# A change to a kernel

A Trainium2 kernel in raw Bass. Each change is traced through the code before it is run; then its result is given, and at the end why.

## The inputs

From the reference program:

~~~python
kernel_name = 'mk_adaln_attn_ffn_d1_seqx_r4_40bc87'
~~~

The reference program's inputs, by name, type and shape:

~~~text
x: float32 [64, 64, 1024]
cond_128: float32 [64, 128]
fside_S_0: float32 [64]
L0_cond_W0: float32 [128, 128]
L0_cond_b0: float32 [128]
L0_cond_W1: float32 [128, 128]
L0_cond_b1: float32 [128]
L0_cond_W2: float32 [128, 8]
L0_cond_b2: float32 [8]
L0_cond_weight: float32 [8, 64, 64, 1]
L0_cond_bias_k: float32 [8, 64]
L0_attn_Wq: float32 [1024, 32, 32]
L0_attn_bq: float32 [32, 32]
L0_attn_Wk: float32 [1024, 32, 1]
L0_attn_bk: float32 [32, 1]
L0_attn_Wv: float32 [1024, 32, 1]
L0_attn_bv: float32 [32, 1]
L0_cond2_weight: float32 [64, 16, 9]
L0_cond2_c_weight: float32 [64, 128]
L0_ffn_packed_weight: uint8 [512, 1024]
L0_ffn_scale: float32 []
L0_ffn_zero_point: float32 []
L0_ffn_bias: float32 [1024]
~~~

## The kernel

This version passes the check below. Parts that the changes do not touch are left out, as marked.

~~~python
import concourse.bass as bass
from concourse import mybir
from contextlib import ExitStack
F32 = mybir.dt.float32
F32R = mybir.dt.float32r
I32 = mybir.dt.int32
U8 = mybir.dt.uint8
U16 = mybir.dt.uint16
ALU = mybir.AluOpType
ACT = mybir.ActivationFunctionType
AX = mybir.AxisListType
P = 128
B, S, D = 64, 64, 1024
DH, NH = 32, 32
KE = 8
R = D // P
G, CG = 4, 16
TAPS, PAD = 9, 4
UB = 4
TU = 2
UT = UB * S
TN = UB // TU
NU = B // UB
NT = NU * TU
SLOTS = 16
SLICES = P // KE
W3 = 3 * DH
MW = P + 1
HALF = D // 2
ZLIM = 1000.0
NXT = 3
NXN = 3
NZ = 12
NP = NU + 1
Z_EARLY = (1, 3, 5)
HALVES = ((0, 512), (512, 1024))
LAST = ((0, 512), (512, 768), (768, 1024))
AT = {}
NCOLS = 0
for _name, _n in (("cond", B), ("w0", P), ("w1", P), ("w2", KE), ("b0", 1), ("b1", 1), ("cbias", G), ("scale", 1), ("zero", 1), ("own", 4), ("b2", KE), ("mixb", P), ("brow", W3), ("ctx", G * CG)):
    AT[_name] = slice(NCOLS, NCOLS + _n)
    NCOLS += _n
def block_program(nc, xt_in, xc_in, cols, mix_w, wq, wvk, conv_w, packed_t, xn_in, bias_in, out):
    ctx = ExitStack()
    with ctx:
        def sb(name, shape, dt=F32):
            return ctx.enter_context(nc.sbuf_tensor(name, shape, dt))
        def ps(name):
            return ctx.enter_context(nc.psum_tensor(name, [P, 512], F32))
        def sem(name):
            return ctx.enter_context(nc.semaphore(name))
# ... lines 52 to 57 left out
        c_lo = sb("c_lo", [P, UB, G, MW], F32R)
        w3 = sb("w3", [P, R, W3])
        z_own = sb("z_own", [P, NZ - 4, TU, W3])
        qkv_bias = sb("qkv_bias", [P, TU, W3])
        top_own = sb("top_own", [P, 2, TU, DH])
        prob = sb("prob", [P, TU, DH, DH])
        num = sb("num", [P, TU, DH])
        qkv_sb = sb("qkv_sb", [P, 2, TU, W3])
        col_sb = sb("col_sb", [P, W3])
        k_max = sb("k_max", [P, TU])
        k_min = sb("k_min", [P, TU])
# ... lines 69 to 83 left out
        rest_lo = sb("rest_lo", [P, P], F32R)
        ident = sb("ident", [P, P])
        ones = sb("ones", [P, P])
        cols_sb = sb("cols_sb", [P, NCOLS])
        cond_sb, w0_sb, w1_sb, w2_sb, b0_sb, b1_sb, cbias_sb, sc, zero, own, b2_all, mixb_all, brow_all, ctx_all = (
            cols_sb[:, at] for at in AT.values())
        b2_sb = b2_all[0:B, :]
        mixb_sb = mixb_all[0:KE, :]
        brow_sb = brow_all[0:NH, :]
        att = sb("att", [B, 2, KE])
        att_s = sb("att_s", [B, 3])
        mix_bias = sb("mix_bias", [P, NT])
        u_bias = sb("u_bias", [P, G, B])
        cbs = sb("cbs", [P, G])
        zp = sb("zp", [P, 5])
        zi = sb("zi", [P, 1], I32)
        flag = sb("flag", [1, 2], I32)
        bias3 = sb("bias3", [P, W3])
        early = u_sb[:, :, :].rearrange("p i t -> p (i t)")
        ctx_sb = early[:, 0:G * P].rearrange("p (g r c) -> p g r c", g=G, r=R)
        att_r = early[0:B, G * P:G * P + P].rearrange("b (q k) -> b q k", k=KE)
        h_sb = early[:, 5 * P:6 * P].rearrange("p (n b) -> p n b", n=2)
        att_t = early[:, 6 * P:8 * P].rearrange("p (s b) -> p s b", s=4)
        wq_home = [xt[:, 1, :, :].rearrange("p r t -> p (r t)")] + [xn[:, c, :, :].rearrange("p t l -> p (t l)") for c in range(3)]
        def wq_at(r):
            return wq_home[r // 2][:, r % 2 * D:r % 2 * D + D]
        def wq_piece(n):
            return (n, (0, DH)) if n < R - 1 else (R - 1, ((0, DH // 2), (DH // 2, DH))[n - R + 1])
        z_late = low4[:, :, :].rearrange("p r q -> p (r q)").bitcast(F32)[:, 0:4 * TU * W3].rearrange("p (a t w) -> p a t w", a=4, t=TU)
        wvk_home = prob[:, 1, 0:16, :].rearrange("p (r q) e -> p r (q e)", r=R)
        mixw = prob[:, 0, 0:8, :].rearrange("p d e -> p (d e)").rearrange("p (q i) -> p q i", i=S)
        p_f = [ps("p_f0"), ps("p_f1")]
        p_conv = [ps("p_conv0"), ps("p_conv1")]
        p_ut = [ps("p_ut0"), ps("p_ut1")]
        p_sm = [ps("p_sm0"), ps("p_sm1")]
        p_mixed = p_ut + p_f
        def mixed_ps():
            return p_sm[0][:, 0:TU * W3].rearrange("p (t w) -> p t w", t=TU)
        def qkv(a):
            return qkv_sb[:, a % 2, :, :]
        def z_ps(a):
            return (p_f[1] if a in Z_EARLY else p_sm[1])[:, 0:TU * W3]
        def z_sb(a):
            return z_own[:, a % NZ, :, :] if a % NZ < NZ - 4 else z_late[:, a % NZ - NZ + 4, :, :]
        def top(a):
            return top_own[:, a % 2, :, :]
        def o_val(k):
            return o_sb[:, (k // TU) % 2, k % TU, :]
        col_ps = p_sm[1][:, 4 * W3:5 * W3]
        o_dram = nc.dram_tensor("o_dram", [NU, CG, UB * G, DH], F32).ap()
        s_small = sem("s_small")
        s_mw = sem("s_mw")
        s_wq = [sem(f"s_wq{i}") for i in range(9)]
        s_wvk = sem("s_wvk")
        s_w3vk = sem("s_w3vk")
        s_cw = sem("s_cw")
        s_ctx = sem("s_ctx")
        s_pk = sem("s_pk")
        s_x = [sem(f"s_xt{i}") for i in range(NXT)]
        s_xn = [sem(f"s_xn{i}") for i in range(NXN)]
        s_bias = sem("s_bias")
        s_xc = [sem(f"s_xcl{i}") for i in range(2)]
        s_out = [sem(f"s_out{i}") for i in range(NXN)]
        s_ow = sem("s_ow")
        s_oc = [sem(f"s_oc{i}") for i in range(2)]
        s_oc_first = [sem(f"s_oc_first{t}") for t in range(TU)]
        s_ident = sem("s_ident")
        s_ones = sem("s_ones")
        s_cwh = sem("s_cwh")
        s_cwl = sem("s_cwl")
        s_pe0 = sem("s_pe0")
        s_act0 = sem("s_act0")
        s_att = sem("s_att")
        s_mixb = sem("s_mixb")
        s_b3 = sem("s_b3")
        s_mixed = sem("s_mixed")
        s_mixt = sem("s_mixt")
        s_mixz = sem("s_mixz")
        s_w3 = sem("s_w3")
        s_col = sem("s_col")
        s_colc = sem("s_colc")
        s_zp = sem("s_zp")
        s_cbs = sem("s_cbs")
        s_flag = sem("s_flag")
        s_rest = sem("s_rest")
        s_nib = sem("s_nib")
        s_wf = sem("s_wf")
        s_cb = sem("s_cb")
        s_ub = sem("s_ub")
        s_z = sem("s_z")
        s_zc = sem("s_zc")
        s_mix = sem("s_mix")
        s_qb = sem("s_qb")
        s_qkv = sem("s_qkv")
        s_top = sem("s_top")
        s_score = sem("s_score")
        s_sub = sem("s_sub")
        s_subp = sem("s_subp")
        s_exp = sem("s_exp")
        s_den = sem("s_den")
# ... lines 184 to 202 left out
        Z_AT = {7: 1, 8: 2, 9: 3, 10: 4, 11: 6, 12: 7, 13: 9, 14: 10, 15: 11}
        def unit_at(d):
            return [v for v in Z_AT if Z_AT[v] == d][0]
        def unit_of(p):
            return max(p - 1, 0)
        def batches(p):
            return range(TN * p, TN * p + TN) if p < TU else range(UB)
        def added(p, g):
            n = G * p + g + 1
            return 3 * n if p < TU else 6 * G + n - G * TU if p == TU else 7 * G + 3 * (n - G * 3)
        def lowered(p, g):
            return G * p + g + 1 if p < TU else G * p + g - 1
        def rows_of(v, p, g):
            n = batches(p)
            return v[:, n[0]:n[-1] + 1, g, :]
        def parts(k):
            return LAST if k == NT - 1 else HALVES
        def ffn_ps(k, n):
            at, end = parts(k)[n]
            return (p_f[0], p_f[1], p_conv[0])[n][:, 0:end - at]
        def columns(v, p):
            return v[:, 0:len(batches(p)) * P]
        def ut_view(v, p, g):
            n = batches(p)
            return v[:, unit_of(p) % 2, :, n[0] * S:n[-1] * S + S].rearrange("p r (n g c) -> p g n r c", n=len(n), g=G)[:, g, :, :, :]
        def weights(nibble, half):
            return w_ffn[:, :, 512 * half:512 * half + 512].rearrange("p r (q e) -> p r q e", e=2)[:, :, :, nibble]
        @block.sync
        def _(eng):
            def load_x(u):
                if u == 1:
                    eng.wait_ge(s_w3, 2)
                if u >= NXT:
                    eng.wait_ge(s_z, u - NXT + 1)
                eng.dma_start(xt[:, u % NXT, :, :], xt_in[u]).then_inc(s_x[u % NXT], 16)
            def load_n(u):
                if u < NXN:
                    eng.wait_ge(s_w3, (4, 6, 9)[u])
                if u >= NXN:
                    eng.wait_ge(s_out[u % NXN], 32 * (u // NXN))
                eng.dma_start(xn[:, u % NXN, :, :], xn_in[u].rearrange("t p l -> p t l")).then_inc(s_xn[u % NXN], 16)
            def load_c(u):
                if u >= 2:
                    eng.wait_ge(s_cl, lowered(u - 1, G - 1))
                if u == 3:
                    eng.wait_ge(s_cl1, 2)
                eng.dma_start(xc[:, u % 2, :, :, :], xc_in[u]).then_inc(s_xc[u % 2], 16)
            def store(k):
                u, t = k // TU, k % TU
                eng.wait_ge(s_res, 2 * k + 2)
                eng.dma_start(out[u, t], xn[:, u % NXN, t, :]).then_inc(s_out[u % NXN], 16)
            def save_o(a, t):
                eng.wait_ge(s_o, TU * a + t + 1)
                eng.dma_start(o_dram[a, :, t * TN * G:(t + 1) * TN * G, :].rearrange("c k d -> k c d"), o_sb[:, a % 2, t, :]).then_inc(s_ow, 16)
            def spread_first(t):
                eng.wait_ge(s_ow, 16 * (t + 1))
                eng.dma_start(o_c[:, 0, t * TN:(t + 1) * TN, :, :].rearrange("p n g d -> p (n g d)"),
                              o_dram[0, :, t * TN * G:(t + 1) * TN * G, :].rearrange("c k d -> c (k d)").unsqueeze(0).broadcast_to([R, CG, TN * G * DH])).then_inc(s_oc_first[t], 16)
            def spread_o(a):
                eng.wait_ge(s_ow, 32 * (a + 1))
                if a >= 2:
                    eng.wait_ge(s_add, added(a - 1, G - 1))
                if a == 3:
                    eng.wait_ge(s_edge, 2)
                eng.dma_start(o_c[:, a % 2, :, :, :].rearrange("p n g d -> p (n g d)"),
                              o_dram[a].rearrange("c k d -> c (k d)").unsqueeze(0).broadcast_to([R, CG, UB * G * DH])).then_inc(s_oc[a % 2], 16)
            def load_bias():
                eng.dma_start(bias_n[:, :], bias_in).then_inc(s_bias, 16)
            def load_packed():
                eng.dma_start(packed[:, :, :], packed_t).then_inc(s_pk, 16)
            def load_conv_weights():
                eng.dma_start(cw[:, :, :, :], conv_w).then_inc(s_cw, 16)
            def load_wq(n):
                r, d = wq_piece(n)
                eng.dma_start(wq_at(r)[:, d[0] * NH:d[1] * NH], wq[:, r, d[0] * NH:d[1] * NH]).then_inc(s_wq[n], 16)
            def load_wvk():
                eng.dma_start(wvk_home, wvk).then_inc(s_wvk, 16)
            eng.dma_start(cols_sb[:, :], cols).then_inc(s_small, 16)
            load_wq(0)
            load_wq(1)
            load_wvk()
            load_wq(2)
            load_wq(3)
            load_x(0)
            load_wq(4)
            load_wq(5)
            load_wq(6)
            load_wq(7)
            load_wq(8)
            load_x(1)
            load_x(2)
            load_packed()
            load_conv_weights()
            load_c(0)
            load_x(3)
            load_x(4)
            load_c(1)
            load_x(5)
            load_n(0)
            save_o(0, 0)
            spread_first(0)
            load_bias()
            save_o(0, 1)
            spread_first(1)
            load_x(6)
            save_o(1, 0)
            save_o(1, 1)
            spread_o(1)
            load_n(1)
            load_c(2)
            load_x(7)
            save_o(2, 0)
            save_o(2, 1)
            load_n(2)
            spread_o(2)
            store(0)
            load_x(8)
            load_c(3)
            save_o(3, 0)
# ... lines 322 to 328 left out
            load_n(3)
            load_x(9)
            save_o(4, 1)
            spread_o(4)
# ... lines 333 to 335 left out
            for i in range(5, NU + 2):
# ... lines 337 to 340 left out
                if i - 3 in Z_AT.values() and unit_at(i - 3) + 2 < NU:
                    load_x(unit_at(i - 3) + 2)
                if i < NU:
                    spread_o(i)
# ... lines 345 to 349 left out
                if i < NU:
                    load_n(i)
            for n, (at, end) in enumerate(LAST):
                eng.wait_ge(s_res, 2 * NT - 1 + n)
                eng.dma_start(out[NU - 1, TU - 1, :, at:end], xn[:, (NU - 1) % NXN, TU - 1, at:end]).then_inc(s_out[(NU - 1) % NXN], 16)
            for n in range(NXN):
                eng.wait_ge(s_out[n], 32 * len(range(n, NU, NXN)) + (32 if n == (NU - 1) % NXN else 0))
        @block.gpsimd
        def _(eng):
            eng.memset(ident[:, :], 0.0).then_inc(s_ident, 1)
            eng.wait_ge(s_ident, 1)
            eng.affine_select(out=ident[:, :], in_=ident[:, :], compare_op=ALU.not_equal, fill=1.0,
                              base=0, pattern=[[-1, P]], channel_multiplier=1).then_inc(s_ident, 1)
            eng.memset(ones[:, :], 1.0).then_inc(s_ones, 1)
            eng.memset(mix_t[:, :, :, :], 0.0).then_inc(s_mixz, 1)
            eng.wait_ge(s_small, 16)
            eng.tensor_copy(ctx_sb[:, :, :, :], ctx_all.rearrange("p (g c) -> p g c", g=G).unsqueeze(2).broadcast_to([P, G, R, CG])).then_inc(s_ctx, 1)
            eng.tensor_scalar(cbs[:, :], cbias_sb, sc, None, ALU.mult).then_inc(s_cbs, 1)
            eng.tensor_scalar(zp[:, 1:2], zero, ZLIM, -ZLIM, ALU.min, ALU.max).then_inc(s_zp, 1)
            eng.wait_ge(s_zp, 1)
# ... lines 370 to 373 left out
            eng.tensor_tensor(zp[:, 3:4], zp[:, 2:3], zero, ALU.subtract).then_inc(s_zp, 1)
            eng.tensor_scalar(zp[:, 4:5], zp[:, 2:3], -1.0, None, ALU.mult).then_inc(s_zp, 1)
            eng.wait_ge(s_zp, 4)
            rest = zp[:, 3:4].broadcast_to([P, P])
# ... lines 378 to 380 left out
            def add_o(p, g):
# ... lines 382 to 386 left out
                if g == 0:
                    eng.wait_ge(s_xc[b % 2], 16 * (b // 2 + 1))
                    if b == 0:
                        eng.wait_ge(s_oc_first[p], 16)
                    else:
                        eng.wait_ge(s_oc[b % 2], 16 * ((b + 1) // 2))
                eng.tensor_tensor(x4[:, :, :, 0:3], x4[:, :, :, 0:3], o.unsqueeze(3).broadcast_to([P, n, DH, 3]), ALU.add).then_inc(s_add, 1)
# ... lines 394 to 399 left out
            def c_low(p, g):
                eng.wait_ge(s_ch, G * p + g + 1)
                if p >= TU:
                    eng.wait_ge(s_conv, G * (p - 1) + g + 1)
                eng.tensor_tensor(rows_of(c_lo, p, g), rows_of(xc[:, unit_of(p) % 2, :, :, :], p, g),
                                  rows_of(c_hi, p, g).bitcast(F32), ALU.subtract).then_inc(s_cl, 1)
            def x_bias(k):
                u = k // TU
                if k % TU == 0 and u:
                    eng.wait_ge(s_add, added(u + 1, G - 1))
                eng.wait_ge(s_xn[u % NXN], 16 * (u // NXN + 1))
                if k == 0:
                    eng.wait_ge(s_bias, 16)
                x = xn[:, u % NXN, k % TU, :]
                eng.tensor_tensor(x, x, bias_n[:, :], ALU.add).then_inc(s_xb, 1)
            def x_o(k):
                u, t = k // TU, k % TU
                eng.wait_ge(s_xb, k + 1)
                eng.wait_ge(s_o, k + 1)
                runs = xn[:, u % NXN, t, :].rearrange("p (d e) -> p d e", d=DH)
                eng.tensor_tensor(runs, runs, o_val(k).unsqueeze(2).broadcast_to([P, DH, D // DH]), ALU.add).then_inc(s_xo, 1)
            def subtract(a, t):
                eng.wait_ge(s_score, TU * a + t + 1)
                eng.wait_ge(s_top, 5 * a + 5)
                eng.tensor_tensor(prob[:, t, :, :], prob[:, t, :, :], top(a)[:, t, :].unsqueeze(2).broadcast_to([P, DH, DH]), ALU.subtract).then_inc(s_subp, 1)
            def split_conv_weights():
                eng.wait_ge(s_cw, 16)
                eng.tensor_copy(cw_hi[:, :, :, :], cw[:, :, :, :]).then_inc(s_cwh, 1)
                eng.wait_ge(s_cwh, 1)
                eng.tensor_tensor(cw_lo[:, :, :, :], cw[:, :, :, :], cw_hi[:, :, :, :].bitcast(F32), ALU.subtract).then_inc(s_cwl, 1)
# ... lines 430 to 475 left out
            add_o(4, 0)
            add_o(4, 1)
            c_low(4, 0)
            add_o(4, 2)
            c_low(4, 1)
            add_o(4, 3)
            c_low(4, 2)
            c_low(4, 3)
            x_bias(6)
            x_o(6)
            x_bias(7)
            x_o(7)
            for p in range(5, NP):
                add_o(p, 0)
                add_o(p, 1)
                c_low(p, 0)
                add_o(p, 2)
                c_low(p, 1)
                add_o(p, 3)
                c_low(p, 2)
                c_low(p, 3)
                x_bias(TU * unit_of(p))
                x_bias(TU * unit_of(p) + 1)
                x_o(TU * unit_of(p))
                x_o(TU * unit_of(p) + 1)
        @block.scalar
        def _(eng):
            eng.dma_start(mixw, mix_w).then_inc(s_mw, 16)
            for n, bias in enumerate((b0_sb, b1_sb)):
                eng.wait_ge(s_pe0, n + 1)
                eng.activation(h_sb[:, n, :], p_sm[0][:, 64 * n:64 * n + 64], ACT.Gelu, bias=bias).then_inc(s_act0, 1)
            eng.wait_ge(s_att, 2)
            eng.activation(att[:, 1, :], att[:, 0, :], ACT.Exp, scale=-1.0, bias=att_s[:, 0:1], accum_out=att_s[:, 1:2]).then_inc(s_act0, 1)
            eng.wait_ge(s_wvk, 16)
            eng.activation(w3[:, :, DH:W3], wvk_home, ACT.Copy).then_inc(s_w3vk, 1)
            for j in range(4):
                eng.wait_ge(s_mixed, j + 1)
                if j == 0:
                    eng.wait_ge(s_mixz, 1)
                for h in range(2):
                    rows = slice(h * S, h * S + S)
                    eng.activation(mix_t[rows, :, h, CG * j:CG * j + CG].rearrange("p t s -> p s t"),
                                   p_mixed[j][rows, :].rearrange("p (s t) -> p s t", t=NT), ACT.Copy).then_inc(s_mixt, 1)
            def convert_weights(half, part):
                eng.wait_ge(s_nib, half + 1)
                eng.wait_ge(s_zp, 5)
                eng.activation(weights(half, part), (low4, packed)[half][:, :, 256 * part:256 * part + 256], ACT.Identity, bias=zp[:, 4:5]).then_inc(s_wf, 1)
            def z_copy(a):
                eng.wait_ge(s_z, a + 1)
                if a >= NZ:
                    eng.wait_ge(s_mix, a - NZ + 1)
                if a == 0:
                    for t in range(TU):
                        ins = eng.activation(z_sb(0)[:, t, :], p_conv[t][:, 0:W3], ACT.Copy)
                    ins.then_inc(s_zc, 1)
                else:
                    eng.activation(z_sb(a).rearrange("p t w -> p (t w)"), z_ps(a), ACT.Copy).then_inc(s_zc, 1)
            def exp(a, t):
                if 0 < TU * a + t < 2 * TU:
                    eng.wait_ge(s_subp, TU * a + t)
                else:
                    eng.wait_ge(s_sub, 1 if a == 0 else TU * (a - 2) + t + 2)
                flat = prob[:, t, :, :].rearrange("p d e -> p (d e)")
                eng.activation(flat, flat, ACT.Exp, scale=float(DH) ** -0.5).then_inc(s_exp, 1)
            def c_high(p, g):
                eng.wait_ge(s_add, added(p, g))
                if p == TU and g == 0:
                    eng.wait_ge(s_edge, 2)
                if p >= TU:
                    eng.wait_ge(s_conv, G * (p - 1) + g + 1)
                eng.activation(rows_of(c_hi, p, g), rows_of(xc[:, unit_of(p) % 2, :, :, :], p, g), ACT.Copy).then_inc(s_ch, 1)
            def u_copy(p, g):
                eng.wait_ge(s_conv, G * p + g + 1)
                if G * p + g >= 2:
                    eng.wait_ge(s_ut, G * p + g - 1)
                else:
                    eng.wait_ge(s_ub, G)
                for i, n in enumerate(batches(p)):
                    bat = UB * unit_of(p) + n
                    ins = eng.activation(u_sb[:, g % 2, i * P:(i + 1) * P], p_conv[g % 2][:, i * P:(i + 1) * P], ACT.Identity,
                                         bias=u_bias[:, g, bat:bat + 1], scale=sc)
                ins.then_inc(s_u, 1)
            def u_high(p, g):
                eng.wait_ge(s_ut, G * p + g + 1)
                b = unit_of(p)
                if b >= 2:
                    eng.wait_ge(s_f, 4 * (b - 1))
                eng.activation(ut_view(u_hi, p, g), columns(p_ut[g % 2], p).rearrange("p (n r c) -> p n r c", n=len(batches(p)), r=R), ACT.Copy).then_inc(s_uh, 1)
            def bias_of_u():
                eng.wait_ge(s_cb, 1)
                eng.wait_ge(s_cbs, 1)
                for g in range(G):
                    eng.activation(u_bias[:, g, :], p_ut[0][:, B * g:B * g + B], ACT.Identity, bias=cbs[:, g:g + 1], scale=sc).then_inc(s_ub, 1)
            z_copy(0)
            convert_weights(0, 0)
# ... lines 571 to 668 left out
                u_copy(p, 3)
                u_high(p, 2)
                u_high(p, 3)
                if a + 1 < NU:
                    exp(a + 1, 0)
        @block.vector
        def _(eng):
            def logits():
                eng.wait_ge(s_small, 16)
                eng.wait_ge(s_pe0, 3)
                eng.scalar_tensor_tensor(out=att[:, 0, :], in0=p_sm[0][0:B, 128:128 + KE], scalar=-1.0, in1=b2_sb, op0=ALU.mult, op1=ALU.subtract).then_inc(s_att, 1)
                eng.wait_ge(s_att, 1)
                eng.tensor_reduce(att_s[:, 0:1], att[:, 0, :], AX.X, ALU.min).then_inc(s_att, 1)
            def normal():
                eng.wait_ge(s_act0, 3)
                eng.reciprocal(att_s[:, 2:3], att_s[:, 1:2]).then_inc(s_att, 1)
                eng.wait_ge(s_att, 3)
                eng.tensor_scalar(att_r[:, :, :], att[:, 1, :].unsqueeze(1).broadcast_to([B, SLICES, KE]), att_s[:, 2:3], None, ALU.mult).then_inc(s_att, 1)
            def slices():
                eng.wait_ge(s_pe0, 4)
                eng.tensor_tensor(att_t[:, :, :], p_sm[0][:, 192:192 + B].unsqueeze(1).broadcast_to([P, 4, B]),
                                  own.unsqueeze(2).broadcast_to([P, 4, B]), ALU.mult).then_inc(s_att, 1)
            def sum_heads(n):
                r, d = wq_piece(n)
                eng.wait_ge(s_wq[n], 16)
                eng.tensor_reduce(w3[:, r, d[0]:d[1]], wq_at(r)[:, d[0] * NH:d[1] * NH].rearrange("p (d h) -> p d h", h=NH),
                                  AX.X, ALU.add).then_inc(s_w3, 1)
            def keep_bias():
                eng.wait_ge(s_pe0, 5)
                eng.tensor_copy(bias3[:, :], p_sm[1][:, 0:W3]).then_inc(s_b3, 1)
            def keep_mix_bias():
                eng.wait_ge(s_pe0, 6)
                for h in range(2):
                    eng.tensor_copy(mix_bias[h * S:h * S + S, :], p_sm[0][h * S:h * S + S, 256 + h:256 + B:2]).then_inc(s_mixb, 1)
            def mark_inexact():
                eng.wait_ge(s_zp, 4)
                eng.tensor_scalar(flag[0:1, 0:1], zp[0:1, 3:4], 0.0, None, ALU.not_equal).then_inc(s_flag, 1)
            logits()
            sum_heads(0)
            normal()
            slices()
            sum_heads(1)
            mark_inexact()
            sum_heads(2)
            keep_bias()
            keep_mix_bias()
            sum_heads(3)
            sum_heads(4)
            sum_heads(5)
            sum_heads(6)
            sum_heads(7)
            sum_heads(8)
            def down(v):
                return v.unsqueeze(2).broadcast_to([P, DH, DH])
            def along(v):
                return v.unsqueeze(1).broadcast_to([P, DH, DH])
            def bias_of_qkv(a):
                for t in range(TU):
                    eng.scalar_tensor_tensor(out=qkv_bias[:, t, :], in0=col_sb[:, :], scalar=mix_bias[:, TU * a + t:TU * a + t + 1],
                                             in1=bias3[:, :], op0=ALU.mult, op1=ALU.add).then_inc(s_qb, 1)
            def softmax_top(a):
                eng.wait_ge(s_mix, a + 1)
                if a:
                    bias_of_qkv(a)
                eng.wait_ge(s_qb, TU * (a + 1))
                eng.tensor_tensor(qkv(a), mixed_ps(), qkv_bias[:, :, :], ALU.add).then_inc(s_qkv, 1)
                q, k = qkv(a)[:, :, 0:DH], qkv(a)[:, :, 2 * DH:W3]
                eng.wait_ge(s_qkv, a + 1)
                for dst, op in ((k_max, ALU.max), (k_min, ALU.min)):
                    eng.tensor_reduce(dst[:, :], k, AX.X, op).then_inc(s_top, 1)
                for n, (dst, src) in enumerate(((top(a), k_max), (top2[:, :, :], k_min))):
                    eng.wait_ge(s_top, 5 * a + n + 1)
                    eng.tensor_tensor(dst, q, src[:, :].unsqueeze(2).broadcast_to([P, TU, DH]), ALU.mult).then_inc(s_top, 1)
                eng.wait_ge(s_top, 5 * a + 4)
                eng.tensor_tensor(top(a), top(a), top2[:, :, :], ALU.max).then_inc(s_top, 1)
            def score(a, t):
                if a:
                    eng.wait_ge(s_num, TU * (a - 1) + t + 1)
                eng.tensor_tensor(prob[:, t, :, :], down(qkv(a)[:, t, 0:DH]), along(qkv(a)[:, t, 2 * DH:W3]), ALU.mult).then_inc(s_score, 1)
            def subtract(a, t):
                eng.wait_ge(s_score, TU * a + t + 1)
                eng.wait_ge(s_top, 5 * a + 5)
                eng.tensor_tensor(prob[:, t, :, :], prob[:, t, :, :], down(top(a)[:, t, :]), ALU.subtract).then_inc(s_sub, 1)
            def sum_exp(a, t):
                eng.wait_ge(s_exp, TU * a + t + 1)
                eng.tensor_reduce(den[:, t, :], prob[:, t, :, :], AX.X, ALU.add).then_inc(s_den, 1)
            def times_v(a, t):
                eng.wait_ge(s_den, TU * a + t + 1)
                eng.tensor_tensor(prob[:, t, :, :], prob[:, t, :, :], along(qkv(a)[:, t, DH:2 * DH]), ALU.mult).then_inc(s_pv, 1)
            def sum_v(a, t):
                eng.wait_ge(s_pv, TU * a + t + 1)
                eng.tensor_reduce(num[:, t, :], prob[:, t, :, :], AX.X, ALU.add).then_inc(s_num, 1)
            def divide(a, t):
                k = TU * a + t
                eng.reciprocal(rden[:, t, :], den[:, t, :]).then_inc(s_rden, 1)
                eng.wait_ge(s_num, k + 1)
                eng.wait_ge(s_rden, k + 1)
                if a >= 2:
                    eng.wait_ge(s_xo, TU * (a - 1))
                    eng.wait_ge(s_ow, 32 * (a - 1))
                eng.tensor_tensor(o_val(k), num[:, t, :], rden[:, t, :], ALU.mult).then_inc(s_o, 1)
            def add_edges():
                eng.wait_ge(s_xc[1], 16)
                eng.wait_ge(s_oc[1], 16)
                for rows, at in ((slice(0, 64), 1), (slice(64, P), 0)):
                    x = xc[rows, 1, :, :, at:at + P].rearrange("p n g (d j) -> p n g d j", j=4)[:, :, :, :, 3 * at]
                    eng.tensor_tensor(x, x, o_c[rows, 1, :, :, :], ALU.add).then_inc(s_edge, 1)
            def c_low(p, g):
                eng.wait_ge(s_ch, G * p + g + 1)
                eng.wait_ge(s_conv, G * (p - 1) + g + 1)
                eng.tensor_tensor(rows_of(c_lo, p, g), rows_of(xc[:, unit_of(p) % 2, :, :, :], p, g),
                                  rows_of(c_hi, p, g).bitcast(F32), ALU.subtract).then_inc(s_cl1, 1)
            def turn_u(p, g):
                eng.wait_ge(s_u, G * p + g + 1)
                if G * p + g >= 2:
                    eng.wait_ge(s_ul, G * p + g - 1)
                eng.transpose(columns(p_ut[g % 2], p), columns(u_sb[:, g % 2, :], p)).then_inc(s_ut, 1)
            def u_low(p, g):
                eng.wait_ge(s_uh, G * p + g + 1)
                eng.tensor_tensor(ut_view(u_lo, p, g), columns(p_ut[g % 2], p).rearrange("p (n r c) -> p n r c", n=len(batches(p)), r=R),
                                  ut_view(u_hi, p, g).bitcast(F32), ALU.subtract).then_inc(s_ul, 1)
            def finish(k, half):
                eng.wait_ge(s_f, 2 * k + half + 1)
                if half == 0:
                    eng.wait_ge(s_xo, k + 1)
                    eng.wait_ge(s_xb, k + 1)
                at, end = parts(k)[half]
                x = xn[:, (k // TU) % NXN, k % TU, at:end]
                eng.tensor_tensor(x, ffn_ps(k, half), x, ALU.add).then_inc(s_res, 1)
            def attend(a, t):
                sum_exp(a, t)
                times_v(a, t)
                sum_v(a, t)
                divide(a, t)
            def scores(a):
                softmax_top(a)
                for t in range(TU):
                    score(a, t)
                    subtract(a, t)
            pairs, low = packed[:, :, :].bitcast(U16), low4[:, :, :].bitcast(U16)
            def low_nibbles():
                eng.wait_ge(s_pk, 16)
                eng.tensor_scalar(low, pairs, 0x0F0F, None, ALU.bitwise_and).then_inc(s_nib, 1)
            def high_nibbles():
                eng.wait_ge(s_nib, 1)
                eng.tensor_scalar(pairs, pairs, 4, 0x0F0F, ALU.logical_shift_right, ALU.bitwise_and).then_inc(s_nib, 1)
# ... lines 815 to 954 left out
                    sum_v(a, 1)
                    divide(a, 1)
                if a + 1 < NU:
                    softmax_top(a + 1)
                if b < NU:
                    turn_u(b + 1, 0)
                    turn_u(b + 1, 1)
                finish(TU * d, 1)
                if b < NU:
                    u_low(b + 1, 0)
                    u_low(b + 1, 1)
                if a + 1 < NU:
                    score(a + 1, 0)
                if b < NU:
                    turn_u(b + 1, 2)
                if a + 1 < NU:
                    subtract(a + 1, 0)
                if b < NU:
                    turn_u(b + 1, 3)
                    u_low(b + 1, 2)
                finish(TU * d + 1, 0)
                if b < NU:
                    u_low(b + 1, 3)
            finish(NT - 1, 1)
            finish(NT - 1, 2)
        @block.tensor
        def _(eng):
            mm = eng.matmul
            def keep_busy(bank, n):
                for _ in range(n):
                    mm(bank[:, 0:P], ones[:, :], ones[:, :], start=True, stop=True)
            def project(a, t, half=None):
                if t == 0 and not half:
                    eng.wait_ge(s_x[a % NXT], 16 * (a // NXT + 1))
                    if a == 1:
                        eng.wait_ge(s_mixt, 8)
                    elif a == 2:
                        eng.wait_ge(s_colc, 1)
                    else:
                        eng.wait_ge(s_zc, a - 1 if a <= Z_EARLY[-1] + 1 else a)
                for r in range(R) if half is None else range(4 * half, 4 * half + 4):
                    last = mm(z_ps(a)[:, t * W3:(t + 1) * W3], xt[:, a % NXT, r, t * P:(t + 1) * P], w3[:, r, :], start=(r == 0), stop=(r == R - 1))
                if t == TU - 1 and half != 0:
                    last.then_inc(s_z, 1)
            def mix(a):
                eng.wait_ge(s_zc, a + 1)
                if a:
                    eng.wait_ge(s_qkv, a)
                for t in range(TU):
                    last = mm(mixed_ps()[:, t, :], mix_t[:, TU * a + t, :, :].rearrange("p h s -> p (h s)"), z_sb(a)[:, t, :], start=True, stop=True)
                last.then_inc(s_mix, 1)
            def conv(p, g):
                if p == 0 and g == 0:
                    eng.wait_ge(s_cwl, 1)
                if G * p + g >= 2:
                    eng.wait_ge(s_u, G * p + g - 1)
                if p == TU and g < 2:
                    eng.wait_ge(s_cl1, g + 1)
                else:
                    eng.wait_ge(s_cl, lowered(p, g))
                n = 0
                for shift in range(2):
                    for w, src in ((cw_hi, c_hi), (cw_hi, c_lo), (cw_lo, c_hi)):
                        last = mm(columns(p_conv[g % 2], p), w[:, shift, g, :], rows_of(src, p, g)[:, :, shift:shift + P], start=(n == 0), stop=(n == 5))
                        n += 1
                last.then_inc(s_conv, 1)
            def product(k, part, r, u, **flags):
                t, (at, end) = k % TU, parts(k)[part]
                return mm(ffn_ps(k, part), u[:, (k // TU) % 2, r, t * P:(t + 1) * P], w_ffn[:, r, at:end], **flags)
            def open_bank(k, part):
                if k and part < 2:
                    eng.wait_ge(s_res, 2 * k + part - 1)
                elif part == 1:
                    eng.wait_ge(s_zc, Z_EARLY[-1] + 1)
                product(k, part, 0, u_hi, start=True, stop=False)
            def linear(k, slot):
                part, n = slot // 4, slot % 4
                if slot == 0:
                    if k == 0:
                        eng.wait_ge(s_wf, 3)
                        eng.wait_ge(s_rest, 2)
                    eng.wait_ge(s_ul, G * (k + 1 if k < TU else k // TU + 2))
                    open_bank(k, 0)
                for r in (2 * n, 2 * n + 1):
                    if r:
                        product(k, part, r, u_hi, start=False, stop=False)
                    if r < R - 1:
                        product(k, part, r, u_lo, start=False, stop=False)
                    else:
                        if part == 0:
                            if k == 0:
                                eng.wait_ge(s_wf, 4)
                            for m in range(1, len(parts(k))):
                                open_bank(k, m)
                            with eng.If(inexact != 0):
                                for q in range(R):
                                    for u in (u_hi, u_lo):
                                        for w in (rest_hi, rest_lo):
                                            for m, (at, end) in enumerate(parts(k)):
                                                mm(ffn_ps(k, m), u[:, (k // TU) % 2, q, (k % TU) * P:(k % TU) * P + P],
                                                   w[:, :].unsqueeze(1).broadcast_to([P, (end - at) // P, P]), start=False, stop=False)
                        product(k, part, r, u_lo, start=False, stop=True).then_inc(s_f, 1)
            def col_sum(r):
                last = mm(col_ps, ones[:, :], w3[:, r, :], start=(r == 0), stop=(r == R - 1))
                if r == R - 1:
                    last.then_inc(s_col, 1)
            def z_first(r):
                eng.wait_ge(s_w3, r + 1 if r < R - 1 else R + 1)
                for t in range(TU):
                    last = mm(p_conv[t][:, 0:W3], xt[:, 0, r, t * P:(t + 1) * P], w3[:, r, :], start=(r == 0), stop=(r == R - 1))
                if r == R - 1:
                    last.then_inc(s_z, 1)
                else:
                    col_sum(r)
            def context():
                eng.wait_ge(s_ctx, 1)
                for g in range(G):
                    last = mm(p_ut[0][:, B * g:B * g + B], ctx_sb[:, g, :, :].rearrange("p r c -> p (r c)"), cond_sb, start=True, stop=True)
                last.then_inc(s_cb, 1)
            eng.wait_ge(s_small, 16)
            mm(p_sm[0][:, 0:B], w0_sb, cond_sb, start=True, stop=True).then_inc(s_pe0, 1)
            eng.wait_ge(s_act0, 1)
            mm(p_sm[0][:, B:2 * B], w1_sb, h_sb[:, 0, :], start=True, stop=True).then_inc(s_pe0, 1)
            eng.wait_ge(s_act0, 2)
            mm(p_sm[0][0:B, 128:128 + KE], h_sb[:, 1, :], w2_sb, start=True, stop=True).then_inc(s_pe0, 1)
            eng.wait_ge(s_att, 4)
            eng.wait_ge(s_ident, 2)
            eng.transpose(p_sm[0][:, 192:192 + B], att_r[:, :, :].rearrange("b q k -> b (q k)"), ident[0:B, 0:B]).then_inc(s_pe0, 1)
            eng.wait_ge(s_ones, 1)
            mm(p_sm[1][:, 0:W3], ones[0:NH, :], brow_sb, start=True, stop=True).then_inc(s_pe0, 1)
            eng.wait_ge(s_att, 5)
            eng.wait_ge(s_mw, 16)
            for n in range(4):
                for j in range(4):
                    rows = slice(32 * j, 32 * j + 32)
                    for h in range(2):
                        last = mm(p_mixed[j][h * S:h * S + S, P * n:P * n + P].rearrange("p (s t) -> p s t", s=4), mixw[rows, n, :], att_t[rows, :, h::2],
                                  start=True, stop=True)
                    if n == 3:
                        last.then_inc(s_mixed, 1)
            mm(p_sm[0][:, 256:256 + B], mixb_sb, att_t[0:KE, 0, :], start=True, stop=True).then_inc(s_pe0, 1)
            eng.wait_ge(s_flag, 1)
            inexact = eng.value_load(flag[0:1, 0:1], min_val=0, max_val=1)
            keep_busy(p_conv[0], 7)
            eng.wait_ge(s_x[0], 16)
            eng.wait_ge(s_w3vk, 1)
            eng.wait_ge(s_b3, 1)
            eng.wait_ge(s_mixb, 2)
            for r in range(R):
                z_first(r)
            col_sum(R - 1)
            eng.wait_ge(s_mixt, 8)
            mix(0)
            project(1, 0, 0)
            project(1, 0, 1)
            project(1, 1, 0)
            context()
            project(1, 1, 1)
            project(2, 0, 0)
            project(2, 0, 1)
            mix(1)
            project(2, 1, 0)
            project(2, 1, 1)
            project(3, 0, 0)
            project(3, 0, 1)
            conv(0, 0)
            project(3, 1, 0)
            project(3, 1, 1)
            conv(0, 1)
            conv(0, 2)
            conv(0, 3)
            project(4, 0, 0)
            project(4, 0, 1)
            project(4, 1, 0)
            project(4, 1, 1)
            mix(2)
            conv(1, 0)
            project(5, 0, 0)
            project(5, 0, 1)
            conv(1, 1)
# ... lines 1135 to 1242 left out
def kernel(**inputs):
# ... lines 1244 to 1246 left out
    def arr(name):
        return np.asarray(inputs[name])
# ... lines 1249 to 1260 left out
    mixb[0:KE] = np.tile(arr("L0_cond_bias_k"), (1, 2))
    brow = np.zeros((P, W3), np.float32)
    brow[0:NH, 0:DH] = arr("L0_attn_bq").T
    brow[0, DH:2 * DH] = arr("L0_attn_bv").reshape(DH)
    brow[0, 2 * DH:] = arr("L0_attn_bk").reshape(DH)
    mix_w = arr("L0_cond_weight").reshape(KE, 4, 4, 4, S).transpose(1, 3, 0, 2, 4).reshape(P, 4, S)
    own = (np.arange(P)[:, None] // KE % 4 == np.arange(4)).astype(np.float32)
    def rows(v):
        return np.broadcast_to(v.reshape(1, -1), (P, v.size))
    small = {"cond": arr("cond_128").T, "w0": arr("L0_cond_W0"), "w1": arr("L0_cond_W1"), "w2": arr("L0_cond_W2"),
             "b0": arr("L0_cond_b0").reshape(P, 1), "b1": arr("L0_cond_b1").reshape(P, 1),
             "cbias": np.tile(arr("fside_S_0").reshape(G, CG).T, (R, 1)),
             "scale": rows(arr("L0_ffn_scale")), "zero": rows(arr("L0_ffn_zero_point")), "own": own, "b2": rows(arr("L0_cond_b2")),
             "mixb": mixb, "brow": brow, "ctx": arr("L0_cond2_c_weight").T}
    arrays = {
        "xt_in": x_t, "xc_in": x_c.reshape(NU, P, UB, G, MW),
        "cols": np.concatenate([small[name] for name in AT], axis=1),
        "mix_w": mix_w,
        "wq": arr("L0_attn_Wq").reshape(P, R, DH * NH),
        "wvk": np.concatenate([arr("L0_attn_Wv").reshape(P, R, DH), arr("L0_attn_Wk").reshape(P, R, DH)], axis=2),
        "conv_w": conv_w.reshape(P, 2, G, P),
# ... lines 1282 to 1287 left out
    for name, a in arrays.items():
        arrays[name] = a = np.ascontiguousarray(a)
        args[name] = nc.dram_tensor(name + "_in", a.shape, mybir.dt.from_np(a.dtype), kind="ExternalInput").ap()
    args["out"] = nc.dram_tensor("out_0", (NU, TU, P, D), F32, kind="ExternalOutput").ap()
# ... lines 1292 to 1295 left out
~~~

## The check

Each version is built for the chip and then run in the instruction-level simulator with its race detector on. The run must end, and the outputs must be finite and agree with the reference within bounds. A version can fail by a data race, a semaphore race, a deadlock, NaN or inf, wrong values, a read of memory that it has not written, or a refusal by the build. The simulator fills memory that was never written with NaN and refuses most reads of bytes that still belong to an earlier tile.

## Change 1, to the kernel above

~~~diff
--- before.py
+++ after.py
@@ -152,6 +152,7 @@
         s_cwh = sem("s_cwh")
         s_cwl = sem("s_cwl")
         s_pe0 = sem("s_pe0")
+        s_br = sem("s_br")
         s_act0 = sem("s_act0")
         s_att = sem("s_att")
         s_mixb = sem("s_mixb")
@@ -281,9 +282,9 @@
             load_wq(0)
             load_wq(1)
             load_wvk()
+            load_x(0)
             load_wq(2)
             load_wq(3)
-            load_x(0)
             load_wq(4)
             load_wq(5)
             load_wq(6)
@@ -501,14 +502,16 @@
         @block.scalar
         def _(eng):
             eng.dma_start(mixw, mix_w).then_inc(s_mw, 16)
-            for n, bias in enumerate((b0_sb, b1_sb)):
+            def gelu(n):
                 eng.wait_ge(s_pe0, n + 1)
-                eng.activation(h_sb[:, n, :], p_sm[0][:, 64 * n:64 * n + 64], ACT.Gelu, bias=bias).then_inc(s_act0, 1)
-            eng.wait_ge(s_att, 2)
-            eng.activation(att[:, 1, :], att[:, 0, :], ACT.Exp, scale=-1.0, bias=att_s[:, 0:1], accum_out=att_s[:, 1:2]).then_inc(s_act0, 1)
-            eng.wait_ge(s_wvk, 16)
-            eng.activation(w3[:, :, DH:W3], wvk_home, ACT.Copy).then_inc(s_w3vk, 1)
-            for j in range(4):
+                eng.activation(h_sb[:, n, :], p_sm[0][:, 64 * n:64 * n + 64], ACT.Gelu, bias=(b0_sb, b1_sb)[n]).then_inc(s_act0, 1)
+            def exp_att():
+                eng.wait_ge(s_att, 2)
+                eng.activation(att[:, 1, :], att[:, 0, :], ACT.Exp, scale=-1.0, bias=att_s[:, 0:1], accum_out=att_s[:, 1:2]).then_inc(s_act0, 1)
+            def copy_vk():
+                eng.wait_ge(s_wvk, 16)
+                eng.activation(w3[:, :, DH:W3], wvk_home, ACT.Copy).then_inc(s_w3vk, 1)
+            def mix_rows(j):
                 eng.wait_ge(s_mixed, j + 1)
                 if j == 0:
                     eng.wait_ge(s_mixz, 1)
@@ -516,6 +519,14 @@
                     rows = slice(h * S, h * S + S)
                     eng.activation(mix_t[rows, :, h, CG * j:CG * j + CG].rearrange("p t s -> p s t"),
                                    p_mixed[j][rows, :].rearrange("p (s t) -> p s t", t=NT), ACT.Copy).then_inc(s_mixt, 1)
+            gelu(0)
+            gelu(1)
+            exp_att()
+            copy_vk()
+            mix_rows(0)
+            mix_rows(1)
+            mix_rows(2)
+            mix_rows(3)
             def convert_weights(half, part):
                 eng.wait_ge(s_nib, half + 1)
                 eng.wait_ge(s_zp, 5)
@@ -694,24 +705,24 @@
                 eng.tensor_reduce(w3[:, r, d[0]:d[1]], wq_at(r)[:, d[0] * NH:d[1] * NH].rearrange("p (d h) -> p d h", h=NH),
                                   AX.X, ALU.add).then_inc(s_w3, 1)
             def keep_bias():
-                eng.wait_ge(s_pe0, 5)
+                eng.wait_ge(s_br, 1)
                 eng.tensor_copy(bias3[:, :], p_sm[1][:, 0:W3]).then_inc(s_b3, 1)
             def keep_mix_bias():
-                eng.wait_ge(s_pe0, 6)
+                eng.wait_ge(s_pe0, 5)
                 for h in range(2):
                     eng.tensor_copy(mix_bias[h * S:h * S + S, :], p_sm[0][h * S:h * S + S, 256 + h:256 + B:2]).then_inc(s_mixb, 1)
             def mark_inexact():
                 eng.wait_ge(s_zp, 4)
                 eng.tensor_scalar(flag[0:1, 0:1], zp[0:1, 3:4], 0.0, None, ALU.not_equal).then_inc(s_flag, 1)
+            sum_heads(0)
+            sum_heads(1)
             logits()
-            sum_heads(0)
             normal()
+            keep_bias()
+            mark_inexact()
             slices()
-            sum_heads(1)
-            mark_inexact()
+            keep_mix_bias()
             sum_heads(2)
-            keep_bias()
-            keep_mix_bias()
             sum_heads(3)
             sum_heads(4)
             sum_heads(5)
@@ -980,9 +991,9 @@
         @block.tensor
         def _(eng):
             mm = eng.matmul
-            def keep_busy(bank, n):
+            def keep_busy(n):
                 for _ in range(n):
-                    mm(bank[:, 0:P], ones[:, :], ones[:, :], start=True, stop=True)
+                    mm(p_f[0][:, 0:P], ones[:, :], ones[:, :], start=True, stop=True)
             def project(a, t, half=None):
                 if t == 0 and not half:
                     eng.wait_ge(s_x[a % NXT], 16 * (a // NXT + 1))
@@ -1000,6 +1011,9 @@
                 eng.wait_ge(s_zc, a + 1)
                 if a:
                     eng.wait_ge(s_qkv, a)
+                else:
+                    eng.wait_ge(s_mixt, 8)
+                    eng.wait_ge(s_mixb, 2)
                 for t in range(TU):
                     last = mm(mixed_ps()[:, t, :], mix_t[:, TU * a + t, :, :].rearrange("p h s -> p (h s)"), z_sb(a)[:, t, :], start=True, stop=True)
                 last.then_inc(s_mix, 1)
@@ -1055,10 +1069,15 @@
                                                    w[:, :].unsqueeze(1).broadcast_to([P, (end - at) // P, P]), start=False, stop=False)
                         product(k, part, r, u_lo, start=False, stop=True).then_inc(s_f, 1)
             def col_sum(r):
+                if r == 0:
+                    eng.wait_ge(s_b3, 1)
                 last = mm(col_ps, ones[:, :], w3[:, r, :], start=(r == 0), stop=(r == R - 1))
                 if r == R - 1:
                     last.then_inc(s_col, 1)
             def z_first(r):
+                if r == 0:
+                    eng.wait_ge(s_x[0], 16)
+                    eng.wait_ge(s_w3vk, 1)
                 eng.wait_ge(s_w3, r + 1 if r < R - 1 else R + 1)
                 for t in range(TU):
                     last = mm(p_conv[t][:, 0:W3], xt[:, 0, r, t * P:(t + 1) * P], w3[:, r, :], start=(r == 0), stop=(r == R - 1))
@@ -1071,20 +1090,27 @@
                 for g in range(G):
                     last = mm(p_ut[0][:, B * g:B * g + B], ctx_sb[:, g, :, :].rearrange("p r c -> p (r c)"), cond_sb, start=True, stop=True)
                 last.then_inc(s_cb, 1)
-            eng.wait_ge(s_small, 16)
-            mm(p_sm[0][:, 0:B], w0_sb, cond_sb, start=True, stop=True).then_inc(s_pe0, 1)
-            eng.wait_ge(s_act0, 1)
-            mm(p_sm[0][:, B:2 * B], w1_sb, h_sb[:, 0, :], start=True, stop=True).then_inc(s_pe0, 1)
-            eng.wait_ge(s_act0, 2)
-            mm(p_sm[0][0:B, 128:128 + KE], h_sb[:, 1, :], w2_sb, start=True, stop=True).then_inc(s_pe0, 1)
-            eng.wait_ge(s_att, 4)
-            eng.wait_ge(s_ident, 2)
-            eng.transpose(p_sm[0][:, 192:192 + B], att_r[:, :, :].rearrange("b q k -> b (q k)"), ident[0:B, 0:B]).then_inc(s_pe0, 1)
-            eng.wait_ge(s_ones, 1)
-            mm(p_sm[1][:, 0:W3], ones[0:NH, :], brow_sb, start=True, stop=True).then_inc(s_pe0, 1)
-            eng.wait_ge(s_att, 5)
-            eng.wait_ge(s_mw, 16)
-            for n in range(4):
+            def mlp(n):
+                if n == 0:
+                    eng.wait_ge(s_small, 16)
+                    mm(p_sm[0][:, 0:B], w0_sb, cond_sb, start=True, stop=True).then_inc(s_pe0, 1)
+                else:
+                    eng.wait_ge(s_act0, n)
+                if n == 1:
+                    mm(p_sm[0][:, B:2 * B], w1_sb, h_sb[:, 0, :], start=True, stop=True).then_inc(s_pe0, 1)
+                if n == 2:
+                    mm(p_sm[0][0:B, 128:128 + KE], h_sb[:, 1, :], w2_sb, start=True, stop=True).then_inc(s_pe0, 1)
+            def turn_att():
+                eng.wait_ge(s_att, 4)
+                eng.wait_ge(s_ident, 2)
+                eng.transpose(p_sm[0][:, 192:192 + B], att_r[:, :, :].rearrange("b q k -> b (q k)"), ident[0:B, 0:B]).then_inc(s_pe0, 1)
+            def bias_rows():
+                eng.wait_ge(s_small, 16)
+                mm(p_sm[1][:, 0:W3], ones[0:NH, :], brow_sb, start=True, stop=True).then_inc(s_br, 1)
+            def mixing(n):
+                if n == 0:
+                    eng.wait_ge(s_att, 5)
+                    eng.wait_ge(s_mw, 16)
                 for j in range(4):
                     rows = slice(32 * j, 32 * j + 32)
                     for h in range(2):
@@ -1092,18 +1118,40 @@
                                   start=True, stop=True)
                     if n == 3:
                         last.then_inc(s_mixed, 1)
-            mm(p_sm[0][:, 256:256 + B], mixb_sb, att_t[0:KE, 0, :], start=True, stop=True).then_inc(s_pe0, 1)
-            eng.wait_ge(s_flag, 1)
-            inexact = eng.value_load(flag[0:1, 0:1], min_val=0, max_val=1)
-            keep_busy(p_conv[0], 7)
-            eng.wait_ge(s_x[0], 16)
-            eng.wait_ge(s_w3vk, 1)
-            eng.wait_ge(s_b3, 1)
-            eng.wait_ge(s_mixb, 2)
-            for r in range(R):
-                z_first(r)
-            col_sum(R - 1)
-            eng.wait_ge(s_mixt, 8)
+            def mixing_bias():
+                eng.wait_ge(s_att, 5)
+                mm(p_sm[0][:, 256:256 + B], mixb_sb, att_t[0:KE, 0, :], start=True, stop=True).then_inc(s_pe0, 1)
+            inexact = None
+            def read_flag():
+                nonlocal inexact
+                eng.wait_ge(s_flag, 1)
+                inexact = eng.value_load(flag[0:1, 0:1], min_val=0, max_val=1)
+            eng.wait_ge(s_ones, 1)
+            keep_busy(8)
+            mlp(0)
+            keep_busy(3)
+            mlp(1)
+            keep_busy(3)
+            mlp(2)
+            bias_rows()
+            keep_busy(4)
+            z_first(0)
+            turn_att()
+            read_flag()
+            keep_busy(4)
+            mixing(0)
+            mixing(1)
+            mixing(2)
+            mixing(3)
+            mixing_bias()
+            z_first(1)
+            z_first(2)
+            z_first(3)
+            z_first(4)
+            z_first(5)
+            z_first(6)
+            z_first(7)
+            col_sum(7)
             mix(0)
             project(1, 0, 0)
             project(1, 0, 1)
~~~

### Trace

1. The diff, hunk by hunk.
- A new semaphore `s_br` is added.
- On sync, `load_x(0)` moves ahead of `load_wq(2)`; it touches `xt[:, 0]` and `s_x[0]`.
- The scalar code is wrapped as `gelu`, `exp_att`, `copy_vk` and `mix_rows`, called in the old order.
- On vector, `keep_bias` waits on `s_br`, `keep_mix_bias` waits on `s_pe0` 5, and the prologue is reordered.
- On tensor, `keep_busy` moves from `p_conv[0]` to `p_f[0]` and is called several times.
- `mix(0)` gains waits on `s_mixt` and `s_mixb`; `col_sum(0)` gains `s_b3`; `z_first(0)` gains `s_x[0]` and `s_w3vk`.
- The tensor prologue is split into functions, with `z_first(0)` before `turn_att` and the mixing.

2. `s_br` and the `s_pe0` counts. The increments of `s_pe0` are now `mlp(0)` 1, `mlp(1)` 2, `mlp(2)` 3, `turn_att` 4 and `mixing_bias` 5. The printed waits are `gelu(n)` at 1 and 2, `logits` at 3, `slices` at 4 and `keep_mix_bias` at 5, each meeting its producer. `keep_bias` waits on `s_br` 1, set only by `bias_rows`. No printed wait asks for 6. One more semaphore joins a list of roughly a hundred, and the Trainium skill gives 256 per core.

3. The move of `load_x(0)`. It has no wait for u = 0 and writes `xt[:, 0]`. `wq_home[0]` is `xt[:, 1]` and the other homes are `xn` slots, so nothing else is staged there. Could another load satisfy `s_x[0]` >= 16? The next load on it is `load_x(3)`, which waits for `s_z` >= 1, and `s_z` first rises at the end of `z_first(7)`. The count is unambiguous.

4. Scalar. The bodies are the same and the call order is the same. `(b0_sb, b1_sb)[n]` gives the same bias operands. `mix_rows(j)` still contains both halves, so `s_mixt` ends at 8.

5. Can the new order deadlock? Tensor runs `s_ones`, `keep_busy(8)`, `mlp(0)` (needs `s_small`), `mlp(1)` (needs `s_act0` 1) and `mlp(2)` (needs `s_act0` 2). Scalar supplies those from `s_pe0` 1 and 2. `bias_rows` then raises `s_br` with no wait beyond `s_small`.
 Vector first runs `sum_heads(0)` and `sum_heads(1)`, which need only DMAs; then `logits` (`s_pe0` 3) brings `s_att` to 2. Scalar runs `exp_att`, making `s_act0` 3, and `normal` takes `s_att` to 4. `keep_bias` raises `s_b3`. Scalar meanwhile runs `copy_vk`, whose `s_wvk` comes from a load with no wait.

6. `z_first(0)` is the blocking point: it needs `s_x[0]` 16, `s_w3vk` 1, `s_w3` 1, and inside `col_sum(0)` `s_b3` 1. None of these depends on `turn_att` or later tensor work: `keep_bias` stands before `slices` on vector. Tensor proceeds.
 `turn_att` needs `s_att` 4, present, and `s_ident` 2 from gpsimd. `read_flag` needs `s_flag`; `mark_inexact` precedes `slices` and needs only `s_zp` 4 from gpsimd. `slices` gets `s_pe0` 4 and makes `s_att` 5, which opens `mixing(0)`. `mixing_bias` makes `s_pe0` 5, `keep_mix_bias` runs, then `sum_heads(2)` onward. The middle trip `z_first(3)` asks `s_w3` 4, set by `sum_heads(3)`; the last, `z_first(7)`, asks 9, set by `sum_heads(8)`. There is no cycle.

7. The accumulation groups left open. `z_first(0)` opens `p_conv[0]` and `p_conv[1]`, and `col_sum(0)` opens columns 384:480 of `p_sm[1]`. Does any other `start=True` hit those banks before `stop`? By the Trainium skill's PSUM page such a start would clear the written bits of the whole bank. Between the first and last trip come `turn_att` (`p_sm[0]`), `keep_busy(4)` (`p_f[0]`), `mixing` (`p_ut` and `p_f`) and `mixing_bias` (`p_sm[0]`). None touches an open bank. `bias_rows` writes `p_sm[1]`, but before `col_sum(0)`. The old `p_conv[0]` target of `keep_busy` would have damaged the group; the new one does not.

8. Collisions in `p_sm[1]`. Vector reads columns 0:96 in `keep_bias` while tensor is to write columns 384:480. The wait `eng.wait_ge(s_b3, 1)` stands before the first `col_sum` matmul. The preceding `z_first` matmuls write `p_conv` only.

9. Collisions in `p_sm[0]`. `mlp(1)` follows `s_act0` 1 and `mlp(2)` follows `s_act0` 2, so the gelu reads are over. `turn_att` follows `s_att` 4, after `logits` has read. `mixing_bias` has its own `s_att` 5, after `slices` has read. Does `mix(0)` overwrite while `keep_mix_bias` reads? It waits `s_mixb` 2, raised by the two copies; the wait removed from the prologue lives there now.

10. `p_f[0]` is also `p_mixed[2]`. All `keep_busy` calls precede `mixing(0)`, and no engine reads the bank until `s_mixed` 3. Could a full-array matmul overlap the row-tile matmul on rows 64:96 in the same bank? It occupies those row groups too, and the tensor page has matmuls starting and completing in program order. Each mixing bank keeps one row tile j. The stale products are overwritten by `start=True` over all 512 columns and both halves.

11. The other waits removed from the prologue. `s_mixt` 8 moved into `mix(0)`, and `project(1)` asks for it again before writing `p_f[1]`. `context` overwrites `p_ut[0]` after `mix(0)`, so `mix_rows(0)` has read. `z_copy(0)` reads `p_conv` after `s_z` 1; `conv(0, 0)` follows `mix(1)`, hence `s_zc` 2.

12. Aliased SBUF. `wvk_home` in `prob[:, 1]` is read before `s_w3vk`, and `mixw` in `prob[:, 0]` before `s_mix` 1; `score(0, t)` follows `softmax_top(0)`, which waits `s_mix` 1. `load_x(1)` still waits `s_w3` 2, so `xt[:, 1]` has been summed, and `load_n(0)` still waits 4. `att_t` inside `u_sb` is last read by `mixing_bias`; `u_copy` waits `s_ub`, behind `context` on tensor.

13. First reads. `ones` is guarded by the `s_ones` wait at the head; `cond_sb` and `brow_sb` by `s_small`. `w3[:, 0, 0:DH]` is guarded by `s_w3` 1 and the rest by `s_w3vk`. `flag` is guarded by `s_flag`. `inexact = None` is bound in the enclosing function, so `nonlocal` is legal, and `linear` uses it only after `read_flag` has stored the register value.

14. Left-out lines. Whether a left-out line calls `keep_busy` with two arguments or waits on `s_pe0` 6 is not visible, and no weight is put on it.

15. Weighing. No fault stands. The riskiest new access is `col_sum(0)` opening a long group in `p_sm[1]` beside the bias rows that vector is copying; `eng.wait_ge(s_b3, 1)` closes it, and no later start reaches that bank before `col_sum(7)`. The forecast is that the version runs to its end with correct values.

Verdict before the run: it passes the check (chance of passing: 90 in 100).

### Result

The version passed the check.

## Why change 1 passed

A near version deadlocked:

~~~text
DeadlockException: Deadlock detected!
simulate(): machine quiescent with 21 timeline(s) still parked — deadlock:
  core 0 I-1116: parked on SemWait { wait: SyncWait { sync_type: semaphore, id: 143, ant_name: Some("s_mixed"), wait_mode: sem_ge_imm, wait_value: Some(1), wait_reg: None }, receive_overhead_ns: 4 }
  core 0 I-2044: parked on SemWait { wait: SyncWait { sync_type: semaphore, id: 137, ant_name: Some("s_pe0"), wait_mode: sem_ge_imm, wait_value: Some(4), wait_reg: None }, receive_overhead_ns: 7 }
[cut]
~~~

From that version to this one:

~~~diff
--- before.py
+++ after.py
@@ -719,8 +719,8 @@
             logits()
             normal()
+            keep_bias()
+            mark_inexact()
             slices()
-            keep_bias()
             keep_mix_bias()
-            mark_inexact()
             sum_heads(2)
             sum_heads(3)
@@ -994,5 +994,5 @@
             def keep_busy(n):
                 for _ in range(n):
-                    mm(p_conv[0][:, 256:256 + P], ones[:, :], ones[:, :], start=True, stop=True)
+                    mm(p_f[0][:, 0:P], ones[:, :], ones[:, :], start=True, stop=True)
             def project(a, t, half=None):
                 if t == 0 and not half:
@@ -1150,7 +1150,5 @@
             z_first(4)
             z_first(5)
-            keep_busy(4)
             z_first(6)
-            keep_busy(4)
             z_first(7)
             col_sum(7)
~~~

The rule comes from the code. An engine issues in program order, so a wait must not stand ahead of the work that leads to its own increment. The new tensor order puts `z_first(0)` before `turn_att()`. `z_first(0)` calls `col_sum(0)`, which waits `eng.wait_ge(s_b3, 1)`. Only `keep_bias()` raises `s_b3`, and it needs just `s_br` 1 from `bias_rows()`, issued earlier on tensor. It holds because vector calls `keep_bias()` before `slices()`, which waits for `s_pe0` 4 from `turn_att()`.

The near version ran `slices()` first. Vector then waited for `s_pe0` 4, which fits I-2044: `slices()` holds the only printed wait for that value. Tensor, stopped at `s_b3` in `col_sum(0)`, could not reach `turn_att()`. Its parked line is in the cut part of the message. `mixing(3)` was never issued, so `mix_rows(0)` waited for `s_mixed` 1, which fits I-1116.

`mark_inexact()` carries a second cycle in the near order. `read_flag()` precedes `mixing_bias()`, while the near vector code put `mark_inexact()` after `keep_mix_bias()`, which needs `s_pe0` 5 from `mixing_bias()`. Moving `keep_bias()` alone would leave that cycle (not run). The passing order places `mark_inexact()` before `slices()`, where it needs only `s_zp` 4.

The trace in hindsight. The forecast was right. Steps 5 and 6 decided it: they walked vector and tensor together and noted that "`keep_bias` stands before `slices` on vector" and that "`mark_inexact` precedes `slices`", the two placements the near version lacked.



The recount agrees: `s_pe0` ends the prologue at 5, `s_att` at 5, `s_w3` at 9, `s_mixt` at 8. Step 2's "roughly a hundred" semaphores is an estimate over left-out lines; 67 are printed, not counting `s_br`. Step 15 ranked the `p_sm[1]` bank overlap first, while the nearest failure was the cycle that step 6 had closed. The pass settles step 14's doubt about unseen callers for the checker; the PSUM points of steps 7 to 10 remain unmeasured on a chip.

To carry over. When one engine's straight-line prologue is reordered, walk each other engine's order beside it: every wait moved earlier needs its increment issued before that producer's engine blocks on something the waiting engine does later.
